# A change to a kernel

A Trainium2 kernel in raw Bass. Each change is traced through the code before it is run; then its result is given, and at the end why.

## The inputs

The reference program's inputs, by name, type and shape:

~~~text
x: float32 [16, 128, 256]
ctx_1024: float32 [16, 128, 256]
g_xattn: float32 [1]
g_ffn: float32 [1]
L0_xattn_ln_g: float32 [256]
L0_xattn_ln_b: float32 [256]
L0_xattn_cln_g: float32 [256]
L0_xattn_cln_b: float32 [256]
L0_xattn_Wq: float32 [256, 1024]
L0_xattn_Wkv: float32 [256, 128]
L0_xattn_Wo: float32 [1024, 256]
L0_xattn_Wff1: float32 [256, 2048]
L0_xattn_Wff2: float32 [1024, 256]
L0_ffn_gate_w: float32 [8, 256]
L0_ffn_up_w: float32 [8, 256, 256]
L0_ffn_up_b: float32 [8, 256]
L0_ffn_down_w: float32 [8, 256, 256]
L0_ffn_down_b: float32 [8, 256]
L0_ffn_sh_up_w: float32 [256, 256]
L0_ffn_sh_up_b: float32 [256]
L0_ffn_sh_down_w: float32 [256, 256]
L0_ffn_sh_down_b: float32 [256]
~~~

## The kernel

This version passes the check below. Parts that the changes do not touch are left out, as marked.

~~~python
from contextlib import ExitStack
import numpy as np
import concourse.bass as bass
from concourse import mybir
F32 = mybir.dt.float32
F32R = mybir.dt.float32r
I32 = mybir.dt.int32
ALU = mybir.AluOpType
ACT = mybir.ActivationFunctionType
AX = mybir.AxisListType
P = 128
NB, D = 16, 256
H, DH = 16, 64
FF = 1024
NE, HID = 8, 256
KT = D // P
NG = NB // 2
GT = 2 * P
# ... lines 19 to 54 left out
ST = 4 * P
TPS = ST // P
TILES = 2 * NB + NE - 1
WINDOW = 4
NWIN = (TILES + 1) // WINDOW
SHIFT = 3
# ... lines 61 to 66 left out
ROW = D + 2 * NE
AHEAD = 2 * GT + P
NTAB = 44
# ... lines 70 to 76 left out
def program(nc, x, ctx_in, g_xattn, g_ffn, ln_g, ln_b, cln_g, cln_b, Wq, Wkv, Wo, Wff1, Wff2,
            gate_w, up_w, up_b, down_w, down_b, sh_up_w, sh_up_b, sh_down_w, sh_down_b, out):
    stack = ExitStack()
    with stack:
        def sb(name, shape, dt=F32):
            return stack.enter_context(nc.sbuf_tensor(name, shape, dt))
        def sem(name):
            return stack.enter_context(nc.semaphore(name))
# ... lines 85 to 96 left out
        ones, before = gate_t[:, 4 * NE:4 * NE + P], gate_t[:, 4 * NE + P:4 * NE + 2 * P]
# ... lines 98 to 100 left out
        NROW = 5 + NE
        cols = sb("cols", [P, KT, NROW])
        gates_in = sb("gates_in", [P, 2])
        gates = sb("gates", [P, 2])
        xs_t = sb("xs", [P, 1024 + NB * D])
        slow_stage, xs = xs_t[:, 0:1024], xs_t[:, 1024:].rearrange("p (b n) -> p b n", n=D)
        ct = sb("ct", [P, 2, D])
        norm_probs = sb("norm_probs", [P, 2, 1024])
        xn = norm_probs[:, 0, :].rearrange("p (a n) -> p a n", a=4)
# ... lines 110 to 114 left out
        oT = [acts[:, 4096 + D * i:4096 + D * (i + 1)].rearrange("p (k n) -> p k n", k=2) for i in (0, 1)]
# ... lines 116 to 119 left out
        pr = norm_probs[:, 1, :].rearrange("p (s h n) -> p s h n", s=2, h=4)
        all_rows = pr.rearrange("p s h n -> p (s h n)")
        rows = all_rows[0:NROW, 0:D]
        down_rows, shared_rows = [all_rows[32:32 + NE, D * i:D * i + D] for i in range(2)]
# ... lines 124 to 139 left out
        rows_g = spare[:, 0:4 * ROW].rearrange("p (s n) -> p s n", s=4)
        routing = sb("routing", [P, 180])
        place_at = iter(range(0, 180, 2))
        def route(width, dt=F32):
            at = next(place_at)
            for _ in range(width // 2 - 1):
                next(place_at)
            t = routing[:, at:at + width]
            return t if dt == F32 else t.bitcast(dt)
        lgt = route(2 * NE).rearrange("p (t e) -> p t e", t=2)
        top = route(2 * NE).rearrange("p (t e) -> p t e", t=2)
        top_at = route(2 * NE, mybir.dt.uint32).rearrange("p (t e) -> p t e", t=2)
        top_e = route(4).rearrange("p (t c) -> p t c", t=2)
# ... lines 153 to 159 stand in the diff
        slot_f = route(4).rearrange("p (t c) -> p t c", t=2)
        slot = route(4, I32)
        taken = route(NE)
        iota_e = route(NE)
        token_step = route(2, I32)
        added = route(NE)
        lgT, lgT_last = xrow_last[0:NE, 0, 0:D], u1[0:NE, :]
        def pairs(rows, k):
            return rows[:, :, D:ROW].rearrange("p t (e k) -> p t e k", k=2)[:, :, :, k:k + 1].rearrange(
                "p t e k -> p t (e k)")
        tokens, tokens_last = [pairs(rows, 0).bitcast(I32) for rows in (xrow, xrow_last)]
        shared = weights[:, 0:2048].rearrange("p (m k n) -> p m k n", m=4, k=KT)
        experts = weights[:, 2048:]
        up_bias, down_bias = [acts[:, NE * D * i:NE * D * (i + 1)].bitcast(F32) for i in range(2)]
        y_biased = [slow_stage[:, 512 + D * i:512 + D * (i + 1)] for i in range(2)]
        biased = [u1, uf]
        consts = tf.rearrange("p k n -> p (k n)")
# ... lines 177 to 188 stand in the diff
        tile_e, tile_sum = [flat_ct[0:1, NTAB * (NE + i):NTAB * (NE + i + 1)] for i in range(2)]
        past = flat_ct[0:1, 10 * NTAB:10 * NTAB + NE]
# ... lines 191 to 198 stand in the diff
        xg = kz
        hs = ct
        hsT = [wkv, odd_h]
# ... lines 202 to 208 stand in the diff
        out_rows = out.rearrange("b p d -> (b p) d")
        bank = [stack.enter_context(nc.psum_tensor(f"bank{i}", [P, 512], F32)) for i in range(8)]
        sc_ps, t_ps, pv_ps, out_ps, mix_ps = bank[0:2], bank[2], bank[3], bank[4], bank[5:8]
        attended = pv_ps[:, 0:GT].rearrange("p (m n) -> p m n", m=2)
        up_ps, dn_ps = bank[0:4], [*bank[5:8], bank[4]]
# ... lines 214 to 287 left out
        tile_biased = sem("tile_biased")
        down_biased = sem("down_biased")
        tables_done = sem("tables_done")
        shares_done = sem("shares_done")
        turns_done = sem("turns_done")
        gathered = [sem(f"gathered{i}") for i in range(4)]
        gT_filled = sem("gT_filled")
        xgh_done = sem("xgh_done")
        xg_ready = sem("xg_ready")
        meta_ready = sem("meta_ready")
        tile_up_filled = sem("tile_up_filled")
        tile_silu_done = sem("tile_silu_done")
        hT_filled = sem("hT_filled")
        hTh_done = sem("hTh_done")
        hT_ready = sem("hT_ready")
        tile_down_filled = sem("tile_down_filled")
        y_copied = sem("y_copied")
        y_added = [sem(f"y_added{i}") for i in range(4)]
        up_filled = sem("up_filled")
# ... lines 307 to 312 stand in the diff
        written = sem("written")
        stored = sem("stored")
        block = stack.enter_context(nc.Block())
        def buffer(n):
            if n < NCA:
                i = n % NSTAGE
                return (stage[:, i, :] if i < 2 else spare[:, 0:1024] if i == 2 else slow_stage), i
            i = (3, 0, 1)[n - NCA]
            return (stage[:, i, :] if i < 2 else slow_stage), i
        park_src = stage[:, 0, :].rearrange("p (k n) -> p k n", k=4)
        park_parts = [stage[:, 1 - i, :].bitcast(F32R).rearrange("p (k n) -> p k n", k=4) for i in range(2)]
        def tile_loop(step):
            for t in range(-2, TILES + 3):
                step(t, t % 4)
        def runs(t):
            return 0 <= t < TILES
# ... lines 329 to 371 left out
        def halves(bank_ap, two):
            return bank_ap[:, :].rearrange("p (a n) -> p a n", a=two)
        @block.sync
        def _(sp):
# ... lines 376 to 422 left out
            for e in range(NE):
                first = sp.value_load(start_at[0:1, e:e + 1], min_val=0, max_val=PAD_ROW - AHEAD)
                sp.dma_start(slot_rows[bass.ds(first, AHEAD)].rearrange("(a p) n -> p a n", p=P),
                             pad_row.unsqueeze(1).broadcast_to((P, AHEAD // P, ROW))).then_inc(pads_stored, 16)
            pads = slot_rows[PAD_ROW:IDLE_ROW].rearrange("(a p) n -> p a n", p=P)
            sp.dma_start(pads[:, :, 0:D], pad_row[:, 0:D].unsqueeze(1).broadcast_to((P, NPAD, D))).then_inc(pads_stored, 16)
            for k in range(NPAD):
                sp.dma_start(pads[:, k, D:ROW], pad_pairs[k % 3].rearrange("p e k -> p (e k)")).then_inc(pads_stored, 16)
# ... lines 431 to 452 left out
            sp.dma_start(tiles_of(out, 0), xs[:, 0:TPS, :]).then_inc(written, 16)
            sp.wait_ge(tables_done, 1)
            sp.wait_ge(routed, 64 * (NG + 1))
            for t in range(TILES):
                if t >= 4:
                    sp.wait_ge(meta_ready, t - 3)
# ... lines 459 to 461 left out
        def _(pool):
# ... lines 463 to 490 left out
            def expert_lo(c):
                src, dst = expert_split(c)
                pool.wait_ge(ring_hi_done, c + 1)
                for m in range(2):
                    for k in range(KT):
                        done = pool.tensor_tensor(dst[:, 2 * m + 1, k], src[:, m, k], dst[:, 2 * m, k].bitcast(F32),
                                                  ALU.subtract)
                done.then_inc(ring_ready, 1)
            def send(rows, k):
                pool.indirect_dma_start(slot_rows[:, :], bass.IndirectOffsetOnAxis(ap=slot[:, k:k + 1], axis=0),
                                        rows[:, k // 2, :], None).then_inc(routed, 16)
            def iteration(g, first=False, last=False):
                for s in range(NU):
                    u = g * NU + s
                    pool.wait_ge(rden_done, u + 1)
                    pool.tensor_tensor(pr[:, s % 2], pr[:, s % 2],
                                       rden[:, s % 2, :].unsqueeze(2).broadcast_to((P, 4, P)),
                                       ALU.mult).then_inc(probs_ready, 1)
                    pool.wait_ge(uh_done, u + 1)
                    pool.tensor_tensor(uT[1][:, s % 2, :], uf[:, :], uT[0][:, s % 2, :].bitcast(F32),
                                       ALU.subtract).then_inc(u_ready, 1)
# ... lines 512 to 518 left out
                    if s == 5 and not first:
                        pool.wait_ge(routed, g * 64)
                        pool.tensor_tensor(tokens, tokens, token_step.unsqueeze(2).broadcast_to((P, 2, NE)), ALU.add
# ... lines 522 to 524 left out
                    if s in PARK_STEPS and not first and not last:
                        k = PARK_STEPS.index(s)
                        pool.wait_ge(park_hi, g * 4 + (k - 3))
                        pool.tensor_tensor(park_parts[1][:, k], park_src[:, k], park_parts[0][:, k].bitcast(F32),
                                           ALU.subtract).then_inc(park_lo, 1)
                    if s == 2 and last:
# ... lines 531 to 536 left out
                        pool.iota(pad_row[:, D:ROW].rearrange("p (e k) -> p e k", k=2)[:, :, 0].bitcast(I32), [[0, NE]],
                                  base=0, channel_multiplier=1)
                        for i, first_token in enumerate((P, NTOK + GT, NTOK + GT + P)):
                            pool.iota(pad_pairs[i][:, :, 0].bitcast(I32), [[0, NE]], base=first_token, channel_multiplier=1)
                        pool.memset(upto.rearrange("p e f -> p (e f)"), 1.0)
                        pool.iota(iota_tile, [[1, NTAB]], base=0, channel_multiplier=0, allow_small_or_imprecise_dtypes=True)
                        pool.iota(tokens_last, [[P, 2], [0, NE]], base=NTOK, channel_multiplier=1).then_inc(pad_done, 1)
                        pool.wait_ge(pad_done, 2)
                        pool.affine_select(out=upto, in_=upto, compare_op=ALU.is_ge, fill=0.0,
                                           base=0, pattern=[[1, NE], [-1, NE]], channel_multiplier=0).then_inc(pad_done, 1)
                    if s == 4 and last:
                        pool.wait_ge(pad_done, 3)
# ... lines 549 to 556 stand in the diff
                if not last:
                    transposed_lo(xnT, g * 2 + 4, xnT_ready)
                if first:
                    pool.memset(xrow[:, :, D:ROW], 0.0).then_inc(token_done, 1)
# ... lines 561 to 571 left out
            expert_lo(2)
# ... lines 573 to 577 left out
                send(xrow, k)
            pool.wait_ge(slots_done, NG + 1)
            for k in range(4):
                send(xrow_last, k)
# ... lines 582 to 606 stand in the diff
                                        ys[:, at:at + D], None, compute_op=ALU.add).then_inc(y_added[t % 4], 16)
            for i in range(4):
                pool.wait_ge(y_added[i], 16 * len(range(i, TILES, 4)) + 16)
        @block.scalar
        def _(act):
# ... lines 612 to 614 left out
            for i, v in enumerate((g_xattn, g_ffn)):
                act.dma_start(gates_in[:, i:i + 1], v.rearrange("(a n) -> a n", a=1).broadcast_to((P, 1))
                              ).then_inc(gates_loaded, 16)
            def transposed_hi(name, g, first, last, dst):
                act.wait_ge(mix_freed, mix_index(name, g, first, last) + 1)
                act.activation(dst[:, :, :], tf[:, :, :], ACT.Copy).then_inc(tfh_done, 1)
            def keys_hi(g, first, last):
# ... lines 622 to 625 left out
                act.activation(kvT[:, :], b[:, 0:GT], ACT.Copy).then_inc(kvT_done, 1)
                for a in range(2):
                    done = act.activation(kz[0][DH * a:DH * a + DH, :, a, :],
                                          b[0:DH, 0:GT].rearrange("p (b n) -> p b n", b=2), ACT.Copy, scale=DH ** -0.5)
                done.then_inc(kh_done, 1)
            def values_hi(g, first, last):
# ... lines 632 to 635 left out
                act.activation(vv[0][:, :, DH:2 * DH], turned_values(b), ACT.Copy).then_inc(vh_done, 1)
            def queries_hi(pair, g, first, last):
                b = mix_ps[mix_bank(f"QP{pair}", g, first, last)]
                act.wait_ge(mix_filled, mix_index(f"QP{pair}", g, first, last) + 1)
                act.activation(q[0][:, 2 * pair:2 * pair + 2, :], halves(b, 2), ACT.Copy).then_inc(qh_done, 1)
            def attended_hi(u, very_first):
# ... lines 642 to 644 left out
                act.activation(oT[0][:, :, :], attended, ACT.Copy).then_inc(oh_done, 1)
            def probs_hi(u, very_first):
# ... lines 647 to 649 left out
                act.activation(pT[0][:, :], t_ps[:, :], ACT.Copy).then_inc(pTh_done, 1)
            def iteration(g, first=False, last=False):
                for s in range(NU + 2):
                    u = g * NU + s
                    if 1 <= s <= NU:
# ... lines 655 to 657 left out
                        act.activation(uT[0][:, (s - 1) % 2, :], uf[:, :], ACT.Copy).then_inc(uh_done, 1)
# ... lines 659 to 662 left out
                    if s < NU:
# ... lines 664 to 668 left out
                        for h in range(4):
                            done = act.activation(pr[:, s % 2, h, :], sc_ps[s % 2][:, h * P:(h + 1) * P], ACT.Exp,
                                                  bias=nmax[:, s % 2, h:h + 1], accum_out=den[:, s % 2, h:h + 1])
# ... lines 672 to 685 left out
                    if s in PARK_STEPS and not first and not last:
                        k = PARK_STEPS.index(s)
                        act.wait_ge(stage_full[0], g * 32 + stage_value(8))
                        act.activation(park_parts[0][:, k], park_src[:, k], ACT.Copy).then_inc(park_hi, 1)
# ... lines 690 to 693 left out
                    if s == 5 and not first:
                        act.wait_ge(x1norm_done, g)
                        act.wait_ge(routed, g * 64)
                        act.activation(xrow[:, :, 0:D], xn[:, 0:2, :], ACT.Copy).then_inc(row_copied, 1)
# ... lines 698 to 701 left out
                    if s == 4 and not first:
                        act.wait_ge(mix_filled, mix_index("X1T", g, first, last) + 1)
                        act.activation(gates_in[:, 0:1], gates[:, 0:1], ACT.Copy)
# ... lines 705 to 713 left out
            def x1_hi(g, b):
                act.activation(xmT[0][:, :, bass.ds(g * GT, GT)], halves(b, KT), ACT.Copy).then_inc(xmh_done, 1)
# ... lines 716 to 718 left out
            def expert_hi(c):
                src, dst = expert_split(c)
                landed(act, NCA + c)
                act.activation(dst[:, 0::2], src, ACT.Copy).then_inc(ring_hi_done, 1)
            def split_hi(n):
                src, hi, _ = chunk_split(n)
                landed(act, n)
                act.activation(hi, src, ACT.Copy).then_inc(chunk_hi_done, 1)
# ... lines 727 to 741 left out
            with act.Fori(1, NG - 1) as g:
                iteration(g)
            iteration(NG - 1, last=True)
# ... lines 745 to 766 stand in the diff
                    if n >= RING:
# ... lines 768 to 786 stand in the diff
        def _(dve):
            def norm_step(call, k, lo, hi, g_ctx, g_x, g_x1, after):
                c = slice(lo, hi)
# ... lines 790 to 803 left out
                elif k == 3:
                    dve.tensor_tensor(mean[:, c], bn[:, c, 1], bn[:, c, 4], ALU.add)
                    dve.tensor_tensor(rt[:, c], bn[:, c, 1], bn[:, c, 4], ALU.subtract)
                    done = dve.tensor_tensor(var[:, c], bn[:, c, 2], bn[:, c, 5], ALU.add)
                elif k == 4:
                    done = dve.tensor_tensor(rt[:, c], rt[:, c], rt[:, c], ALU.mult)
                elif k == 5:
                    done = dve.scalar_tensor_tensor(var[:, c], rt[:, c], D / 4.0, var[:, c], ALU.mult, ALU.add)
                elif k == 6:
                    dve.tensor_scalar(mean[:, c], mean[:, c], 0.5, None, ALU.mult)
                    for at, a, b in ((slice(0, 2), 1.0, EPS), (slice(2, 4), 1.0 + EPS, EPS * EPS), (slice(4, 6), 1.0, EPS)):
                        if lo <= at.start < hi:
                            done = dve.tensor_scalar(var[:, at], var[:, at], a / D, b, ALU.mult, ALU.add)
                elif k == 7:
                    done = dve.tensor_scalar(ry[:, c].bitcast(I32), var[:, c].bitcast(I32), -0.5, float(RSQRT_GUESS),
                                             ALU.mult, ALU.add)
                elif k % 3 == 2:
                    done = dve.tensor_tensor(rt[:, c], ry[:, c], ry[:, c], ALU.mult)
                elif k % 3 == 0:
                    done = dve.scalar_tensor_tensor(rt[:, c], rt[:, c], -0.5, var[:, c], ALU.mult, ALU.mult)
                else:
                    done = dve.scalar_tensor_tensor(ry[:, c], rt[:, c], 1.5, ry[:, c], ALU.add, ALU.mult)
                done.then_inc(ln_step, 1)
            def norm_apply(call, tiles, dst, col, done):
                dve.wait_ge(ln_step, ln_base(call) + LN_STEPS)
                for i, t in enumerate(tiles):
                    last = dve.tensor_scalar(dst[:, i, :], t, mean[:, col + i:col + i + 1], ry[:, col + i:col + i + 1],
                                             ALU.subtract, ALU.mult)
                last.then_inc(done, 1)
            def x_tiles(g):
                return [xs[:, bass.ds(g * 2 + i, 1), :].rearrange("p a n -> p (a n)") for i in range(2)]
# ... lines 835 to 865 left out
            def values_lo(g, first, last, gn):
                b = mix_ps[mix_bank("V", g, first, last)]
                dve.wait_ge(vh_done, gn + 1)
                dve.tensor_tensor(vv[1][:, :, DH:2 * DH], turned_values(b), vv[0][:, :, DH:2 * DH].bitcast(F32),
                                  ALU.subtract).then_inc(mix_freed, 1)
            def queries_lo(pair, g, first, last, gn):
                b = mix_ps[mix_bank(f"QP{pair}", g, first, last)]
                dve.wait_ge(qh_done, gn * 4 + (pair + 1))
                dve.tensor_tensor(q[1][:, 2 * pair:2 * pair + 2, :], halves(b, 2),
                                  q[0][:, 2 * pair:2 * pair + 2, :].bitcast(F32), ALU.subtract).then_inc(mix_freed, 1)
            def early_lo(n):
                src, hi, lo = chunk_split(n)
                dve.wait_ge(chunk_hi_done, n)
                dve.tensor_tensor(lo, src, hi.bitcast(F32), ALU.subtract).then_inc(chunk_split_done[n], 1)
# ... lines 880 to 899 left out
            def first_lo(dst, count, ready):
                dve.wait_ge(tfh_done, count)
                dve.tensor_tensor(dst[1], tf[:, :, :], dst[0].bitcast(F32), ALU.subtract).then_inc(ready, 1)
# ... lines 903 to 909 left out
            dve.tensor_tensor(gw_t[:, 1], gate_cols, gw_t[:, 0].bitcast(F32), ALU.subtract).then_inc(gw_done, 1)
            dve.wait_ge(down_rows_in, 32)
            dve.tensor_tensor(down_rows, down_rows, shared_rows, ALU.add).then_inc(down_sums_done, 1)
# ... lines 913 to 922 left out
            def x1_lo(g, b):
                at = bass.ds(g * GT, GT)
# ... lines 925 to 1059 left out
            def best_experts(n):
                dve.wait_ge(route_step, n * ROUTE_STEPS + 1)
                dve.tensor_tensor(gap, top[:, :, 1], top[:, :, 0], ALU.subtract).then_inc(gap_done, 1)
# ... lines 1063 to 1068 left out
            def hot_choices(n):
                dve.wait_ge(route_step, n * ROUTE_STEPS + 3)
                dve.tensor_tensor(hot, top_e.unsqueeze(3).broadcast_to((P, 2, 2, NE)),
                                  iota_e.unsqueeze(1).unsqueeze(1).broadcast_to((P, 2, 2, NE)), ALU.is_equal
                                  ).then_inc(route_step, 1)
            def choose(n):
                dve.wait_ge(route_step, n * ROUTE_STEPS + 4)
                dve.tensor_tensor(chosen[:, 0:2 * NE].rearrange("p (t e) -> p t e", t=2), hot[:, :, 0, :], hot[:, :, 1, :],
                                  ALU.add).then_inc(chosen_done, 1)
            def choice_total(n):
                dve.wait_ge(gexp_done, n + 1)
                dve.tensor_scalar(total, second, 1.0, 1e-20, ALU.add, ALU.add).then_inc(route_step, 1)
# ... lines 1081 to 1083 left out
            def choice_weights(n):
                dve.wait_ge(route_step, n * ROUTE_STEPS + 6)
                dve.tensor_scalar(weight[:, :, 0], inverse, gates[:, 1:2], None, ALU.mult)
                dve.scalar_tensor_tensor(weight[:, :, 1], second, gates[:, 1:2], inverse, ALU.mult, ALU.mult
                                         ).then_inc(route_step, 1)
            def weight_parts(n):
                dve.wait_ge(route_step, n * ROUTE_STEPS + 7)
                dve.tensor_tensor(weight8, weight.unsqueeze(3).broadcast_to((P, 2, 2, NE)), hot, ALU.mult
                                  ).then_inc(route_step, 1)
            def weight_sums(n, rows):
                dve.wait_ge(route_step, n * ROUTE_STEPS + 8)
                dve.tensor_tensor(pairs(rows, 1), weight8[:, :, 0, :], weight8[:, :, 1, :], ALU.add).then_inc(route_step, 1)
            def token_ranks(b):
                dve.tensor_tensor(rank, b[:, 0:2 * NE].rearrange("p (t e) -> p t e", t=2),
                                  taken.unsqueeze(1).broadcast_to((P, 2, NE)), ALU.add)
                return dve.tensor_copy(added, b[:, 2 * NE:3 * NE])
            def slot_parts(n):
                dve.wait_ge(route_step, n * ROUTE_STEPS + 9)
                dve.tensor_tensor(taken, taken, added, ALU.add)
                dve.tensor_tensor(slots8, rank.unsqueeze(2).broadcast_to((P, 2, 2, NE)), hot, ALU.mult
                                  ).then_inc(route_step, 1)
            def slot_sums(n):
                dve.wait_ge(route_step, n * ROUTE_STEPS + 10)
                dve.tensor_reduce(slot_f, slots8, AX.X, ALU.add).then_inc(route_step, 1)
# ... lines 1108 to 1110 left out
            def residual(g):
                dve.wait_ge(wo_done, g * NU + NU)
                at = xs[:, bass.ds(g * 2, 2), :]
                dve.scalar_tensor_tensor(at, halves(out_ps, 2), gates[:, 0:1], at, ALU.mult, ALU.add
                                         ).then_inc(x1_done, 1)
            def window_shares():
                for k in range(WIN_TILES):
                    dve.memset(shares[:, k:k + 1], float(1 << (SHIFT * k)))
# ... lines 1119 to 1126 stand in the diff
            for g in range(2, NG):
                dve.wait_ge(x_in[g], 16)
            def counts_so_far(at):
                dve.scalar_tensor_tensor(hist[at][0:1, :], iota_e[0:1, :], -float(REGION), taken[0:1, :], ALU.mult, ALU.add)
# ... lines 1131 to 1135 left out
            counts_so_far(1)
            with dve.Fori(LATE_GROUPS + 1, NG - 1) as g:
                iteration(g)
            iteration(NG - 1, last=True)
# ... lines 1140 to 1146 stand in the diff
                    use = USE_DOWN[j] + pair
                    at = xs[:, TPS * j + 2 * pair:TPS * j + 2 * pair + 2, :]
                    dve.wait_ge(dn_filled, use)
                    dve.wait_ge(dn_freed, use)
                    dve.scalar_tensor_tensor(at, halves(dn_ps[use % 4], 2), gates[:, 1:2], at, ALU.mult, ALU.add
                                             ).then_inc(dn_freed, 1)
            links = 0
            def link(ins):
                nonlocal links
                links += 1
                ins.then_inc(table_step, 1)
                dve.wait_ge(table_step, links)
            def tables():
                link(dve.tensor_scalar(count_i.bitcast(I32), taken[0:1, :], P - 1.0, None, ALU.add))
                link(dve.tensor_scalar(count_t.bitcast(I32), count_i.bitcast(I32), 7, None, ALU.logical_shift_right))
                link(dve.scalar_tensor_tensor(ntiles, iota_e[0:1, :], -float(REGION // P), count_t.bitcast(I32),
                                              ALU.mult, ALU.add))
                dve.tensor_scalar(past, ntiles, -1.0, float(REGION // P), ALU.mult, ALU.add)
                link(dve.tensor_tensor(upto_n, upto, ntiles.unsqueeze(1).broadcast_to((1, NE, NE)), ALU.mult))
                link(dve.tensor_reduce(ends, upto_n, AX.X, ALU.add))
                link(dve.tensor_tensor(tile_cmp, iota_tile.unsqueeze(2).broadcast_to((1, NTAB, NE)),
                                       ends.unsqueeze(1).broadcast_to((1, NTAB, NE)), ALU.is_ge))
                link(dve.tensor_reduce(tile_e, tile_cmp[:, :, 0:NE - 1], AX.X, ALU.add))
                link(dve.tensor_tensor(tile_cmp, tile_cmp, past.unsqueeze(1).broadcast_to((1, NTAB, NE)), ALU.mult))
                link(dve.tensor_reduce(tile_sum, tile_cmp, AX.X, ALU.add))
                dve.tensor_tensor(tile_row, iota_tile, tile_sum, ALU.add).then_inc(tables_done, 1)
            def window_table():
                for half in range(2):
                    at = WINDOW * half
                    done = dve.tensor_tensor(
                        by_window[:, :, at:at + WINDOW],
                        tile_e[:, at:at + WINDOW * NWIN].rearrange("p (w k) -> p w k", k=WINDOW),
                        shares[:, at:at + WINDOW].unsqueeze(1).broadcast_to((1, NWIN, WINDOW)), ALU.mult)
                link(done)
                link(dve.tensor_reduce(window_f, by_window, AX.X, ALU.add))
                dve.tensor_copy(window, window_f).then_inc(tables_done, 1)
# ... lines 1183 to 1202 stand in the diff
            for k in range(LN_STEPS):
                norm_step(NG + 1, k, 4, 6, None, None, g, (x1norm_done, g))
            norm_apply(NG + 1, x_tiles(g), xrow_last[:, :, 0:D], 4, x1norm_done)
# ... lines 1206 to 1211 stand in the diff
            link(take_logits(g, gl))
            best_logits(g)
            best_experts(g)
# ... lines 1215 to 1223 left out
            token_ranks(gl[:, GT + 2 * NE:]).then_inc(dn_freed, 1)
            dve.wait_ge(dn_freed, USE_GL + 1)
            slot_parts(g)
# ... lines 1227 to 1239 stand in the diff
            experts_of = None
            def tile_step(t, c):
# ... lines 1242 to 1280 stand in the diff
            tile_loop(tile_step)
        @block.tensor
        def _(pe):
            def matmul3(ps, wts, mov, first, last):
# ... lines 1285 to 1298 left out
            def norm_T(name, g, first, last, gn):
# ... lines 1300 to 1302 left out
                transposes(b, xn[:, 0:2] if isx else xn[:, 2:4]).then_inc(mix_filled, 1)
# ... lines 1304 to 1326 left out
            def logits(b, g):
                for k in range(KT):
                    done = matmul3(b[:, 0:GT], [w[k] for w in gw],
                                   [t[:, k, bass.ds(g * GT, GT)] for t in xmT], k == 0, k == KT - 1)
# ... lines 1331 to 1354 left out
            def project(u, s, last_of_group):
                at = out_ps[:, (s % 2) * D:(s % 2 + 1) * D]
# ... lines 1357 to 1366 left out
            def iteration(g, first=False, last=False):
# ... lines 1368 to 1386 left out
                def hidden(s):
# ... lines 1388 to 1390 left out
                    for i in range(2):
                        if i == 1 and s >= 2:
                            attend(u - 2, s, first and s == 2)
                        for k in range(KT):
                            at = slice(i * FF + s * P, i * FF + (s + 1) * P)
# ... lines 1396 to 1398 left out
                for s in range(NU + 2):
# ... lines 1400 to 1412 left out
                    if s == 4 and not first:
                        b = mix("X1T", g, first, last)
                        pe.wait_ge(x1norm_done, g)
                        transposes(b, xn[:, 0:2]).then_inc(mix_filled, 1)
# ... lines 1417 to 1438 left out
                    if 1 <= s <= NU:
# ... lines 1440 to 1443 left out
                        for b in range(2):
                            for n, w in enumerate(wf2):
                                pe.matmul(out_ps[:, b * D:(b + 1) * D], uT[0][:, (s - 1) % 2, b * P:(b + 1) * P],
# ... lines 1447 to 1449 left out
                        for b in range(2):
                            done = pe.matmul(out_ps[:, b * D:(b + 1) * D], uT[1][:, (s - 1) % 2, b * P:(b + 1) * P],
# ... lines 1452 to 1471 left out
            for k in range(KT):
                done = pe.transpose(bank[0][:, k * NROW:(k + 1) * NROW], rows[:, k * P:(k + 1) * P],
# ... lines 1474 to 1496 left out
            def shared_up(j, parts=((0, 0), (0, 1), (1, 0), (1, 1))):
                for m, k in parts:
                    if j >= 2 and k == 0:
                        pe.wait_ge(silu_done, (j - 2) * KT + m + 1)
                    done = matmul3(up_ps[2 * (j % 2) + m][:, :], [shared[:, a, k, m * P:(m + 1) * P] for a in range(2)],
                                   [t[:, k, j * ST:(j + 1) * ST] for t in xmT], k == 0, k == KT - 1)
# ... lines 1503 to 1509 stand in the diff
                    for k in range(KT):
                        done = matmul3(b, [hh[:, j % 2, a, k, t * P:(t + 1) * P] for a in range(2)],
                                       [shared[:, 2 + a, k, 0:D] for a in range(2)], k == 0, k == KT - 1)
                    if t % 2 == 1:
                        done.then_inc(dn_filled, 1)
            def expert_w(e):
                def w(m, k, at, n):
                    return experts[:, bass.ds(e * 2048 + ((m * KT + k) * HID + at), n)]
# ... lines 1518 to 1543 left out
            experts_of = None
            def tile_step(t, c):
                nonlocal experts_of
                w, k = divmod(max(t - 2, 0), WINDOW)
# ... lines 1548 to 1570 stand in the diff
                    done.then_inc(tile_up_filled, 1)
                if runs(t + 2):
                    g = (t + 2) % 4
                    pe.wait_ge(gathered[g], 16 * ((t + 2) // 4 + 1))
                    b = bank[c % 2]
                    for kt in range(KT):
                        done = pe.transpose(b[:, kt * P:(kt + 1) * P], rows_g[:, g, kt * P:(kt + 1) * P], ident[:, :])
                    done.then_inc(gT_filled, 1)
                if runs(t - 1):
                    pe.wait_ge(tile_silu_done, t)
                    b = bank[4 + (c + 1) % 2]
                    for kt in range(KT):
                        done = pe.transpose(b[:, kt * P:(kt + 1) * P], hs[:, (c + 1) % 2, kt * P:(kt + 1) * P], ident[:, :])
                    done.then_inc(hT_filled, 1)
                if runs(t - 2):
# ... lines 1586 to 1593 stand in the diff
                    done.then_inc(tile_down_filled, 1)
            tile_loop(tile_step)
_INS = ["x", "ctx_1024", "g_xattn", "g_ffn", "L0_xattn_ln_g", "L0_xattn_ln_b", "L0_xattn_cln_g", "L0_xattn_cln_b",
        "L0_xattn_Wq", "L0_xattn_Wkv", "L0_xattn_Wo", "L0_xattn_Wff1", "L0_xattn_Wff2", "L0_ffn_gate_w",
        "L0_ffn_up_w", "L0_ffn_up_b", "L0_ffn_down_w", "L0_ffn_down_b", "L0_ffn_sh_up_w", "L0_ffn_sh_up_b",
        "L0_ffn_sh_down_w", "L0_ffn_sh_down_b"]
def kernel(**inputs):
# ... lines 1601 to 1608 left out
    args.append(nc.dram_tensor("out_x", (4 + NB, P, D), F32, kind="ExternalOutput").ap())
# ... lines 1610 to 1612 left out
~~~

## The check

Each version is built for the chip and then run in the instruction-level simulator with its race detector on. The run must end, and the outputs must be finite and agree with the reference within bounds. A version can fail by a data race, a semaphore race, a deadlock, NaN or inf, wrong values, a read of memory that it has not written, or a refusal by the build. The simulator fills memory that was never written with NaN and refuses most reads of bytes that still belong to an earlier tile.

## Change 1, to the kernel above

~~~diff
--- before.py
+++ after.py
@@ -153,7 +153,8 @@
         hot = route(4 * NE).rearrange("p (t c e) -> p t c e", t=2, c=2)
         gap, second, total, inverse = [route(2) for _ in range(4)]
         weight = route(4).rearrange("p (t c) -> p t c", t=2)
-        hist = [route(NE), route(NE)]
+        hist_t = route(2 * NE).rearrange("p (k e) -> p k e", k=2)
+        hist = [hist_t[:, k, :] for k in range(2)]
         weight8 = routing[:, 0:4 * NE].rearrange("p (t c e) -> p t c e", t=2, c=2)
         rank = route(2 * NE).rearrange("p (t e) -> p t e", t=2)
         slots8 = routing[:, 0:4 * NE].rearrange("p (t c e) -> p t c e", t=2, c=2)
@@ -177,12 +178,12 @@
         pad_row = consts[:, 0:ROW]
         window = consts[0:1, 272:272 + NWIN].bitcast(I32)
         tile_row = consts[0:1, 282:282 + NTAB].bitcast(I32)
-        turn = consts[0:1, 326:326 + NTAB].bitcast(I32)
         iota_tile = consts[0:1, 370:370 + NTAB]
         upto = consts[0:1, 414:414 + NE * NE].rearrange("p (e f) -> p e f", e=NE)
         start_at = consts[0:1, 478:478 + NE].bitcast(I32)
         shares = consts[0:1, 486:486 + WIN_TILES]
-        late, early = consts[0:1, 494:494 + NE], consts[0:1, 502:502 + NE]
+        late_early = consts[0:1, 494:494 + 2 * NE].rearrange("p (k e) -> p k e", k=2)
+        late, early = [late_early[:, k, :] for k in range(2)]
         meta = th[:, 0:2 * TILES].rearrange("p (t n) -> p t n", n=2)
         flat_ct = ct.rearrange("p a n -> p (a n)")
         tile_cmp = flat_ct[0:1, 0:NTAB * NE].rearrange("p (t e) -> p t e", e=NE)
@@ -191,8 +192,11 @@
         ends, ntiles = slots8[0:1, 1, 0, :], slots8[0:1, 1, 1, :]
         by_window = flat_ct[0:1, 0:WIN_TILES * NWIN].rearrange("p (w k) -> p w k", k=WIN_TILES)
         by_expert = slow_stage[0:1, 0:NTAB * (NE - 1)].rearrange("p (t e) -> p t e", e=NE - 1)
-        turn_f, floor_0, floor_1, shared_turn = [slow_stage[0:1, 320 + 48 * i:320 + 48 * i + (NE if i else NTAB)]
-                                                 for i in range(4)]
+        turn_f = slow_stage[0:1, 320:320 + NTAB]
+        turn_code = consts[0:1, 326:326 + NTAB].bitcast(I32)
+        floor, near = [slow_stage[0:1, 368 + 16 * i:368 + 16 * (i + 1)].rearrange("p (k e) -> p k e", k=2) for i in range(2)]
+        far, code = [slow_stage[0:1, 400 + 8 * i:408 + 8 * i] for i in range(2)]
+        turns = [slow_stage[0:1, 416 + 48 * i:416 + 48 * i + NTAB].bitcast(I32) for i in range(2)]
         count_i, count_t = slots8[0:1, 0, 0, :], slots8[0:1, 0, 1, :]
         window_f = routing[0:1, 0:NWIN]
         upto_n = flat_ct[0:1, 0:NE * NE].rearrange("p (e f) -> p e f", e=NE)
@@ -202,7 +206,7 @@
         pad_pairs = [flat_ct[:, 2 * NE * i:2 * NE * (i + 1)].rearrange("p (e k) -> p e k", k=2) for i in range(3)]
         ys = norm_probs.rearrange("p a n -> p (a n)")
         hh = q_t.rearrange("p a m n -> p (a m n)").rearrange("p (s a m n) -> p s a m n", s=2, a=2, m=KT)
-        hf = xn.rearrange("p a n -> p (a n)").rearrange("p (m n) -> p m n", m=KT)
+        hf = norm_probs.rearrange("p s (m n) -> p s m n", m=KT)
         slot_rows = nc.dram_tensor("slot_rows", (IDLE_ROW + 4 * P, ROW), F32).ap()
         parked = nc.dram_tensor("parked", (NE - PARK_FROM, P, 4, KT * HID), F32).ap()
         bias_copy = nc.dram_tensor("bias_copy", (2, NE, D), F32).ap()
@@ -307,6 +311,7 @@
         silu_done = sem("silu_done")
         hh_done = sem("hh_done")
         h_ready = sem("h_ready")
+        last_h_ready = sem("last_h_ready")
         dn_filled = sem("dn_filled")
         gl_filled = sem("gl_filled")
         dn_freed = sem("dn_freed")
@@ -549,8 +554,8 @@
                         for i in range(4):
                             r = slice(32 * i, 32 * i + 32)
                             pool.dma_start(out[0, r, :], pad_row[r, 0:D]).then_inc(y_added[i], 16)
-                    if s in (5, 6) and last:
-                        expert_lo(s - 5)
+                    if s in (4, 5) and last:
+                        expert_lo(s - 4)
                     if first:
                         for n in CHUNK_SLOT.get(s, []):
                             split_lo(n)
@@ -582,25 +587,30 @@
             def store_tiles(j):
                 pool.wait_ge(dn_freed, USE_DOWN[j] + 2)
                 pool.dma_start(tiles_of(out, j), xs[:, TPS * j:TPS * j + TPS, :]).then_inc(stored, 16)
+            for m in range(KT):
+                step = TPS - 1
+                pool.wait_ge(hh_done, step * KT + m + 1)
+                pool.tensor_tensor(hh[:, step % 2, 1, m, :], hf[:, step % 2, m, :], hh[:, step % 2, 0, m, :].bitcast(F32),
+                                   ALU.subtract).then_inc(last_h_ready, 1)
             for j in range(1, TPS):
                 store_tiles(j)
             pool.wait_ge(written, 16)
             pool.wait_ge(stored, 16 * (TPS - 1))
             for t in range(TILES):
-                pool.wait_ge(y_copied, t + 1)
                 if t == 1:
                     pool.wait_ge(turns_done, 1)
                 if t >= 1:
-                    due = pool.value_load(turn[0:1, t:t + 1], min_val=0, max_val=16)
+                    due_1, due_2 = [pool.value_load(turns[i][0:1, t:t + 1], min_val=0, max_val=16) for i in range(2)]
                 if t >= 3:
                     pool.wait_ge(y_added[(t - 3) % 4], 16 * ((t - 3) // 4) + 32)
                 if t >= 2:
-                    pool.wait_ge(y_added[(t - 2) % 4], due + (16 * ((t - 2) // 4) + 16))
+                    pool.wait_ge(y_added[(t - 2) % 4], due_2 + (16 * ((t - 2) // 4) + 16))
                 if t >= 1:
-                    pool.wait_ge(y_added[(t - 1) % 4], due + (16 * ((t - 1) // 4) + 16))
+                    pool.wait_ge(y_added[(t - 1) % 4], due_1 + (16 * ((t - 1) // 4) + 16))
                 else:
                     for i in range(4):
                         pool.wait_ge(y_added[i], 16)
+                pool.wait_ge(y_copied, t + 1)
                 pool.sem_inc(send_steps, 1)
                 at = (t % RING) * D
                 pool.indirect_dma_start(out_rows, bass.IndirectOffsetOnAxis(ap=meta[:, t, 0:1].bitcast(I32), axis=0),
@@ -745,22 +755,29 @@
             def hidden_hi(step):
                 for m in range(KT):
                     act.wait_ge(up_filled, step * KT + m + 1)
-                    if step > 0:
-                        act.wait_ge(h_ready, step * KT + m - KT + 1)
-                    act.activation(hf[:, m, :], up_ps[2 * (step % 2) + m][:, :], ACT.Silu, bias=cols[:, m, 4:5]
+                    if step >= 2:
+                        act.wait_ge(h_ready, (step - 2) * KT + m + 1)
+                    act.activation(hf[:, step % 2, m, :], up_ps[2 * (step % 2) + m][:, :], ACT.Silu, bias=cols[:, m, 4:5]
                                    ).then_inc(silu_done, 1)
                     act.wait_ge(silu_done, step * KT + m + 1)
                     if m == 0 and step >= 2:
                         act.wait_ge(dn_filled, USE_DOWN[step - 2] + 1)
-                    act.activation(hh[:, step % 2, 0, m, :], hf[:, m, :], ACT.Copy).then_inc(hh_done, 1)
+                    act.activation(hh[:, step % 2, 0, m, :], hf[:, step % 2, m, :], ACT.Copy).then_inc(hh_done, 1)
             hidden_hi(0)
+            hidden_hi(1)
             act.wait_ge(dn_filled, USE_X1T + 1)
             x1_hi(NG - 1, dn_ps[USE_X1T % 4])
-            hidden_hi(1)
             second_exp(NG - 1)
             hidden_hi(2)
             hidden_hi(3)
             def tile_step(t, c):
+                if runs(t + 2):
+                    act.wait_ge(gT_filled, t + 3)
+                    act.activation(xg[0][:, c % 2], halves(bank[c % 2], 4)[:, 0:2, :], ACT.Copy).then_inc(xgh_done, 1)
+                if runs(t - 1):
+                    act.wait_ge(hT_filled, t)
+                    act.activation(hsT[0][(c + 1) % 2][:, :, :], halves(bank[4 + (c + 1) % 2], 4)[:, 0:2, :], ACT.Copy
+                                   ).then_inc(hTh_done, 1)
                 if runs(t - 3):
                     n = t - 3
                     act.wait_ge(down_biased, n + 1)
@@ -768,19 +785,8 @@
                         act.wait_ge(y_added[n % 4], 16 * (n // 4))
                     act.activation(ys[:, (n % RING) * D:(n % RING) * D + D], y_biased[(c + 1) % 2], ACT.Copy,
                                    scale=meta[:, n, 1:2]).then_inc(y_copied, 1)
-                if runs(t + 2):
-                    act.wait_ge(gT_filled, t + 3)
-                    act.activation(xg[0][:, c % 2], halves(bank[c % 2], 4)[:, 0:2, :], ACT.Copy).then_inc(xgh_done, 1)
-                if runs(t - 1):
-                    act.wait_ge(hT_filled, t)
-                    if t >= 3:
-                        act.wait_ge(tile_down_filled, t - 2)
-                    act.activation(hsT[0][(c + 1) % 2][:, :, :], halves(bank[4 + (c + 1) % 2], 4)[:, 0:2, :], ACT.Copy
-                                   ).then_inc(hTh_done, 1)
                 if runs(t):
                     act.wait_ge(tile_biased, t + 1)
-                    if t >= 2:
-                        act.wait_ge(hT_filled, t - 1)
                     act.activation(hs[:, c % 2, :], biased[c % 2][:, :], ACT.Silu).then_inc(tile_silu_done, 1)
             tile_loop(tile_step)
         @block.vector
@@ -1119,8 +1125,6 @@
                 dve.tensor_scalar(late, hist[0][0:1, :], -1.0, float(P), ALU.mult, ALU.add)
                 dve.tensor_scalar(early, hist[1][0:1, :], -1.0, 2.0 * P, ALU.mult, ALU.add).then_inc(shares_done, 1)
                 dve.wait_ge(shares_done, 1)
-                dve.tensor_tensor(early, early, late, ALU.max).then_inc(shares_done, 1)
-                dve.wait_ge(shares_done, 2)
             dve.wait_ge(gates_done, 1)
             iteration(0, first=True)
             dve.sem_inc(slots_done, 1)
@@ -1140,7 +1144,7 @@
             def hidden_lo(step, ms=(0, 1)):
                 for m in ms:
                     dve.wait_ge(hh_done, step * KT + m + 1)
-                    dve.tensor_tensor(hh[:, step % 2, 1, m, :], hf[:, m, :], hh[:, step % 2, 0, m, :].bitcast(F32),
+                    dve.tensor_tensor(hh[:, step % 2, 1, m, :], hf[:, step % 2, m, :], hh[:, step % 2, 0, m, :].bitcast(F32),
                                       ALU.subtract).then_inc(h_ready, 1)
             def add_shared(j, pairs_of=(0, 1)):
                 for pair in pairs_of:
@@ -1183,20 +1187,29 @@
             def turn_table(part):
                 if part == 0:
                     dve.wait_ge(ring_ready, NPOS)
-                    link(dve.tensor_scalar(floor_0, ntiles, -float(P), 2.0 * P, ALU.mult, ALU.add))
-                    dve.scalar_tensor_tensor(floor_1, floor_0, -float(P), hist[1][0:1, :], ALU.add, ALU.add)
-                    link(dve.tensor_tensor(floor_0, floor_0, hist[0][0:1, :], ALU.add))
-                    link(dve.tensor_tensor(floor_0, floor_0, floor_1, ALU.max))
-                    link(dve.tensor_tensor(late[:, 1:], early[:, 1:], floor_0[:, 0:NE - 1], ALU.max))
-                    link(dve.tensor_scalar(shared_turn[:, 1:], late[:, 1:], 0.0, 16.0, ALU.is_gt, ALU.mult))
+                    link(dve.tensor_scalar(far, ntiles, -float(P), float(P), ALU.mult, ALU.add))
+                    link(dve.tensor_tensor(floor, hist_t[0:1], far.unsqueeze(1).broadcast_to((1, 2, NE)), ALU.add))
+                    dve.tensor_tensor(near[:, :, 0:NE - 1], floor[:, :, 0:NE - 1], late_early[:, :, 1:], ALU.max)
+                    link(dve.scalar_tensor_tensor(far[:, 0:NE - 1], floor[:, 0, 0:NE - 1], float(P), late[:, 1:],
+                                                  ALU.add, ALU.max))
+                    link(dve.tensor_scalar(near, near, 0.0, 2.0, ALU.is_gt, ALU.mult))
+                    link(dve.scalar_tensor_tensor(code[:, 0:NE - 1], far[:, 0:NE - 1], 0.0, near[:, 0, 0:NE - 1],
+                                                  ALU.is_gt, ALU.add))
+                    link(dve.scalar_tensor_tensor(code[:, 0:NE - 1], near[:, 1, 0:NE - 1], 2.0, code[:, 0:NE - 1],
+                                                  ALU.mult, ALU.add))
                 elif part == 1:
                     link(dve.tensor_tensor(by_expert, iota_tile.unsqueeze(2).broadcast_to((1, NTAB, NE - 1)),
                                            ends[:, 0:NE - 1].unsqueeze(1).broadcast_to((1, NTAB, NE - 1)), ALU.is_equal))
                     link(dve.tensor_tensor(by_expert, by_expert,
-                                           shared_turn[:, 1:].unsqueeze(1).broadcast_to((1, NTAB, NE - 1)), ALU.mult))
+                                           code[:, 0:NE - 1].unsqueeze(1).broadcast_to((1, NTAB, NE - 1)), ALU.mult))
                 else:
                     link(dve.tensor_reduce(turn_f, by_expert, AX.X, ALU.max))
-                    dve.tensor_copy(turn, turn_f).then_inc(turns_done, 1)
+                    link(dve.tensor_copy(turn_code, turn_f))
+                    dve.tensor_scalar(turns[0], turn_code, 3, 16, ALU.logical_shift_left, ALU.bitwise_and)
+                    dve.tensor_scalar(turns[1], turn_code, 4, 16, ALU.logical_shift_left, ALU.bitwise_and)
+                    link(dve.tensor_scalar(turn_f.bitcast(I32), turn_code, 2, 16, ALU.logical_shift_left, ALU.bitwise_and))
+                    dve.tensor_tensor(turns[1][:, 1:], turns[1][:, 1:], turn_f.bitcast(I32)[:, 0:NTAB - 1], ALU.bitwise_or
+                                      ).then_inc(turns_done, 1)
             g = NG - 1
             residual(g)
             dve.wait_ge(x1_done, NG)
@@ -1206,6 +1219,7 @@
             hidden_lo(0)
             dve.wait_ge(dn_filled, USE_X1T + 1)
             x1_lo(g, dn_ps[USE_X1T % 4]).then_inc(dn_freed, 1)
+            hidden_lo(1)
             gl = dn_ps[USE_GL % 4]
             dve.wait_ge(gl_filled, 1)
             dve.tensor_copy(lgT_last, gl[0:NE, 0:GT]).then_inc(lgt_done, 1)
@@ -1227,13 +1241,11 @@
             slot_sums(g)
             dve.wait_ge(routed, 64 * NG)
             slot_numbers(g)
-            hidden_lo(1)
+            add_shared(0)
+            hidden_lo(2)
             dve.wait_ge(pad_done, 3)
             dve.wait_ge(pads_stored, 16 * (NE + 1 + NPAD))
             tables()
-            hidden_lo(2)
-            add_shared(0)
-            hidden_lo(3)
             add_shared(1)
             window_table()
             add_shared(2)
@@ -1242,39 +1254,42 @@
                 nonlocal experts_of
                 w, k = divmod(max(t - 2, 0), WINDOW)
                 k += min(t - 2, 0)
-                if t == -2:
-                    dve.wait_ge(tables_done, 2)
-                if t == -2 or t > 2 and k == 0:
+                def pick_meta(n, at):
+                    e = dve.snap((experts_of >> (SHIFT * at)) & (NE - 1))
+                    dve.tensor_copy(meta[:, n, :], rows_g[:, n % 4, bass.ds(e * 2 + D, 2)]).then_inc(meta_ready, 1)
+                if t > 2 and k == 0:
                     experts_of = dve.value_load(window[0:1, w:w + 1])
                 if t == 0:
                     dve.wait_ge(bias_in, 32)
                 if runs(t):
                     e = dve.snap((experts_of >> (SHIFT * (k + 2))) & (NE - 1))
                     dve.wait_ge(tile_up_filled, t + 1)
-                    if t >= 2:
-                        dve.wait_ge(tile_silu_done, t - 1)
                     dve.tensor_tensor(biased[c % 2][:, :], bank[2 + c % 2][:, 0:HID], up_bias[:, bass.ds(e * HID, HID)],
                                       ALU.add).then_inc(tile_biased, 1)
                 if runs(t + 2):
                     dve.wait_ge(xgh_done, t + 3)
                     dve.tensor_tensor(xg[1][:, c % 2], halves(bank[c % 2], 4)[:, 0:2, :], xg[0][:, c % 2].bitcast(F32),
                                       ALU.subtract).then_inc(xg_ready, 1)
-                if t < 0:
-                    add_shared(3, (t + 2,))
-                if t in (0, 1, 2):
-                    turn_table(t)
                 if runs(t - 1):
                     dve.wait_ge(hTh_done, t)
                     dve.tensor_tensor(hsT[1][(c + 1) % 2][:, :, :], halves(bank[4 + (c + 1) % 2], 4)[:, 0:2, :],
                                       hsT[0][(c + 1) % 2][:, :, :].bitcast(F32), ALU.subtract).then_inc(hT_ready, 1)
-                if runs(t + 2):
-                    e = dve.snap((experts_of >> (SHIFT * (k + 4))) & (NE - 1))
-                    dve.tensor_copy(meta[:, t + 2, :], rows_g[:, (c + 2) % 4, bass.ds(e * 2 + D, 2)]
-                                    ).then_inc(meta_ready, 1)
+                if t < 0:
+                    add_shared(3, (t + 2,))
+                if t == -1:
+                    turn_table(0)
+                    dve.wait_ge(tables_done, 2)
+                    experts_of = dve.value_load(window[0:1, 0:1])
+                    for n in range(2):
+                        pick_meta(n, n)
+                if t in (0, 1):
+                    turn_table(t + 1)
+                if t >= 0 and runs(t + 2):
+                    pick_meta(t + 2, k + 4)
                 if runs(t - 2):
                     e = dve.snap((experts_of >> (SHIFT * k)) & (NE - 1))
                     dve.wait_ge(tile_down_filled, t - 1)
-                    if t >= 4:
+                    if t > TILES:
                         dve.wait_ge(y_copied, t - 3)
                     dve.tensor_tensor(y_biased[c % 2], bank[6 + c % 2][:, 0:D], down_bias[:, bass.ds(e * D, D)],
                                       ALU.add).then_inc(down_biased, 1)
@@ -1503,7 +1518,10 @@
                     if k == KT - 1:
                         done.then_inc(up_filled, 1)
             def shared_down(j, tiles=range(TPS)):
-                pe.wait_ge(h_ready, KT * j + KT)
+                if j < TPS - 1:
+                    pe.wait_ge(h_ready, KT * j + KT)
+                else:
+                    pe.wait_ge(last_h_ready, KT)
                 for t in tiles:
                     use = USE_DOWN[j] + t // 2
                     b = (down_bank(use) if t % 2 == 0 else dn_ps[use % 4])[:, t % 2 * D:t % 2 * D + D]
@@ -1548,23 +1566,24 @@
                 k += min(t - 2, 0)
                 if t == -2:
                     pe.wait_ge(silu_done, KT * (TPS - 1))
+                if t == -1:
+                    pe.wait_ge(tables_done, 2)
+                    experts_of = pe.value_load(window[0:1, 0:1])
                 if t in (-1, 0):
                     shared_down(3, (t + 3,))
                 if t == 0:
-                    pe.wait_ge(tables_done, 2)
                     pe.wait_ge(silu_done, KT * TPS)
                     pe.wait_ge(ring_ready, NPOS)
                     pe.wait_ge(weights_in, 16 * (NE - PARK_FROM))
                 if t in (1, 2):
                     pe.wait_ge(dn_freed, USE_DOWN[3] if t == 1 else NUSE)
-                if t == 0 or t > 2 and k == 0:
+                if t > 2 and k == 0:
                     experts_of = pe.value_load(window[0:1, w:w + 1])
                 if runs(t):
                     e = pe.snap((experts_of >> (SHIFT * (k + 2))) & (NE - 1))
                     b = bank[2 + c % 2][:, 0:HID]
-                    if t >= 2:
-                        pe.wait_ge(tile_biased, t - 1)
-                    pe.wait_ge(xg_ready, t + 1)
+                    if t < 3:
+                        pe.wait_ge(xg_ready, t + 1)
                     for kt in range(KT):
                         done = matmul3(b, [x[:, c % 2, kt, :] for x in xg], [expert_w(e)(a, kt, 0, HID) for a in range(2)],
                                        kt == 0, kt == KT - 1)
@@ -1586,8 +1605,6 @@
                     e = pe.snap((experts_of >> (SHIFT * k)) & (NE - 1))
                     b = bank[6 + c % 2][:, 0:D]
                     pe.wait_ge(hT_ready, t - 1)
-                    if t >= 4:
-                        pe.wait_ge(down_biased, t - 3)
                     for kt in range(KT):
                         done = matmul3(b, [x[c % 2][:, kt, :] for x in hsT],
                                        [expert_w(e)(2 + a, kt, 0, D) for a in range(2)], kt == 0, kt == KT - 1)
~~~

### Trace

1. Hunks in order.
 - `hist` becomes two slices of one `hist_t`.
 - `late_early` and `turn_code` reuse `consts` columns. `floor`, `near`, `far`, `code`, `turns` sit in `slow_stage` 368 to 508.
 - `hf` covers both halves of `norm_probs`. Semaphore `last_h_ready` is new.
 - Pool: `expert_lo` at s 4, 5; step-3 hidden low parts; separate `due_1`, `due_2`; `y_copied` wait moved later.
 - ScalarE: `hidden_hi` waits two steps back, `hidden_hi(1)` precedes `x1_hi`, `tile_step` is reordered and loses two waits.
 - VectorE: the max in `window_shares` goes, the turn table is new, `hidden_lo` and `add_shared` move, `tile_step` loses waits.
 - TensorE: `shared_down(3)` waits on `last_h_ready`, the window load moves to t = -1, three waits go or shrink.

2. Layout. `route(16)` takes the same columns as two `route(8)` calls, so later offsets stay. `by_expert` ends at 44*7 = 308, `turn_f` is 320:364, `floor` 368:384, `near` 384:400, `far` 400:408, `code` 408:416, `turns` 416:460 and 464:508. `y_biased` starts at 512. No overlap.

3. Does the turn table read unwritten bytes? `near[:, :, 0:NE - 1]` is written, then `tensor_scalar(near, near, ...)` reads column 7 too. Those bytes are in `slow_stage`, which `buffer` uses whole as a weight chunk; `wait_ge(ring_ready, NPOS)` comes first, so they hold weights. Column 7 is never used later. The read is defined.

4. Turn values. `near` is 0 or 2, so `code` = far + 2*near0 + 4*near1, at most 7. `<<3 & 16` picks bit 1, `<<4 & 16` bit 0, `<<2 & 16` bit 2. The last is moved one tile later into `turns[1]`.
 near0 = 0 means `hist[0]` of e is at most P(n-1) and `hist[0]` of e+1 at least P: last tile of e and first of e+1 are disjoint. near1 does this for last against second tile, hence the shift. far does it for second last against first.
 Could `ALU.max` lose a bit when several experts share an end? An expert with n = 0 gives floor = hist + P > 0, so code 7, and the maximum is 7. With n[e+1] = 1, far = hist + P > 0, so tile t waits for t-2 as well. A part-filled single tile sets late; a part-filled second tile sets early. Every needed wait is encoded.

5. The chain of links. `near` is unlinked but the linked `far` follows it; `turns[0]` and `turns[1]` precede a linked operation, and the OR increments `turns_done`. `turn_f` is overwritten only after the linked copy to `turn_code`. Shift then mask is all int32, and SBUF operands are legal.

6. Pool adds. At t = 1 Pool waits `turns_done` before the loads. Each `y_added[i]` has one add in flight, since t-3 is always awaited in full, so tile t-4 on the same semaphore was awaited at t-1. No wait has two possible fillers.

7. `hf`, `hh` and the shared pipeline. `hidden_hi(2)` waits `h_ready` 1, 2 and `hidden_hi(3)` 3, 4, which `hidden_lo(0)` and `hidden_lo(1)` supply. Slot 1 is `pr`: its last readers are the TensorE transposes of the last iteration, ahead of `up_filled` in TensorE order.
 Pool writes `hh` slot 1 low after `hh_done` 7, 8. ScalarE before that waits `dn_filled, USE_DOWN[1] + 1`. `gl_filled` is separate, so a use after GL is full when `dn_filled` reaches its index, and +1 covers both pairs. `shared_down(1)` has thus finished reading. `ys` overwrites slot 1 only after tile down results, which follow TensorE's `last_h_ready` wait.

8. Removed TensorE wait `tile_biased`: up t writes `bank[2 + c % 2]`, last read for t-2. At step t-1 TensorE waited `tile_silu_done, t - 1`, which follows that bias. Removed `down_biased, t - 3`: at step t it waits `hT_ready, t - 1`, from VectorE step t-1, after VectorE's bias of tile t-4 at step t-2. Both are implied.

9. `xg_ready` is awaited only for t < 3. For t = 3, TensorE at step 2 waited `hT_ready, 1`, produced at VectorE step 1, where the new order puts `xg[1]` of tile 3 before `hsT[1]` of tile 0. For t = 20, step 19 waits `hT_ready` 18, from VectorE step 18, after `xg_ready` 21. The same chain protects `bank[c % 2]`, which is refilled after up t.

10. Removed ScalarE waits. `hsT[0]` for tile t-1 replaces tile t-3, read by down at TensorE step t-1; `hT_filled, t` comes from step t, and the Trainium skill says matmuls start and complete in program order. `hs` for t replaces t-2, transposed at step t-1; `hT_filled, t` covers it.

11. Removed VectorE waits. `biased` t against the silu of t-2: `tile_up_filled, t + 1` follows TensorE's silu wait at step t-1. `y_biased` for tile t-2 against the copy of t-4: that copy is in ScalarE step t-1, and `hTh_done, t` is ScalarE step t, a queue the Trainium skill calls strict FIFO. At t = TILES + 1 there is no `hTh_done` wait, and `if t > TILES` keeps the explicit one. The edge is covered.

12. Metadata. At t = -1 tiles 0 and 1 use positions 0 and 1, after `xgh_done` 2, hence after both gathers. At t = 0, k = -2, so position 2 for tile 2; at t = 5, k = 3, position 7 for tile 7; at t = 6 the new window gives k = 0, position 4 for tile 8. `meta_ready` increments keep their order, and gather 4 waits for the first. Window reads on TensorE and VectorE follow `tables_done` 2.

13. Cycles in the loop? ScalarE step t waits TensorE step t. TensorE step t waits VectorE of t-1 or earlier and silu t-1. VectorE step t waits TensorE and ScalarE of step t. Silu t waits VectorE's first operation of step t. No ring forms. At t = -1 VectorE waits for `ring_ready`, produced by Pool before its sends after the last iteration.

14. Moves that meet left-out lines. `hidden_hi(1)` before `x1_hi` requires `shared_up(1)` ahead of the last logits on TensorE; those lines are not printed. `expert_lo(0)` at s = 4 needs `expert_hi(0)` not to depend on Pool's s = 5; not printed either. Pool at s = 4 already waits for `uh_done`, which ScalarE does at its s = 5, so some lag is tolerated. Neither shows a fault in printed code.

15. Weighing. Every removed wait has a printed chain, and the new table is consistent. The riskiest new access is TensorE's read of `xg[1]` for t ≥ 3, closed by `hT_ready` after the VectorE reordering. What is left is a possible deadlock from an unseen order. The forecast is that the version passes.

Verdict before the run: it passes the check (chance of passing: 77 in 100).

### Result

The version passed the check. It also gave the right result on a Trainium2 chip.

## Why change 1 passed

A near version failed with a data race:

~~~text
RaceCondition: Single-core race (core 0)
WRITE(xs) without proper synchronization with prior op READ(xs) which is Activation instruction #838, but this WRITE is only synchronized with Activation instructions through #837.
Prior Instruction I-3347 : ACT Activation wait:S[y_added0]>=144 out=[dt.float32@norm_probs_set+1024:[[2048, 128], [1, 256]]] in=[dt.float32@xs_set+512:[[5120, 128], [1, 256]], 0, dt.float32@th_set+73:[[256, 128], [1, 1]], 0] func=ActivationFunctionType.Copy  update:S[y_copied]++1
[cut]
~~~

From that version to this one:

~~~diff
--- before.py
+++ after.py
@@ -1290,4 +1290,6 @@
                     e = dve.snap((experts_of >> (SHIFT * k)) & (NE - 1))
                     dve.wait_ge(tile_down_filled, t - 1)
+                    if t > TILES:
+                        dve.wait_ge(y_copied, t - 3)
                     dve.tensor_tensor(y_biased[c % 2], bank[6 + c % 2][:, 0:D], down_bias[:, bass.ds(e * D, D)],
                                       ALU.add).then_inc(down_biased, 1)
~~~

The weakest place is the reuse of `y_biased`, two buffers filled by VectorE and emptied by ScalarE's scaled copy. The change narrows VectorE's `wait_ge(y_copied, t - 3)` from `t >= 4` to `t > TILES`.

With TILES = 2*16 + 8 - 1 = 39, steps 4 to 39 still run `dve.wait_ge(hTh_done, t)`. That increment comes from ScalarE's step t, one step after the copy of tile t-4 on the same in-order queue. At t = 40 `runs(t - 1)` is false, so this wait vanishes, while `runs(t - 2)` still writes tile 38 into `y_biased[0]`. Only the retained `y_copied` wait, value 37, orders that write after the copy of tile 36.

The near version lacks exactly those two lines. Its message names the copy of tile 36: `y_added0` >= 144 is 16*(36//4), `th_set+73` is column 1 of entry 36, and `xs_set+512` is `y_biased[0]`. VectorE is synchronized through #837 and the copy is #838. Likely #837 is step 39's `hsT[0]` activation, now placed just before that copy.

The deciding rule, that a reused buffer needs an ordering edge from its last reader, comes from the message; the edge itself comes from the code.

The trace in hindsight. The forecast was right. Step 11 decided it: it derived the `hTh_done` chain and named the last trip that writes `y_biased`, where only `if t > TILES` remains.

Step 13 is false in "VectorE step t waits TensorE and ScalarE of step t". At t = -1, `add_shared(3, (1,))` waits for the `dn_filled` of tile 3, which TensorE issues in step 0. No cycle follows, because nothing that TensorE waits for before that `shared_down` comes from VectorE's work after its `dn_filled` wait.

Step 13's "produced by Pool before its sends", step 7's "last readers" and step 14's two order questions rested on left-out lines. The pass settles that none of these orders deadlocks or races in the simulator; the chip run gave right results.

To carry over. When a direct buffer-reuse wait is replaced by an implied chain through another semaphore, run the loop's drain trips and check that the chain's wait still executes on each trip that writes the buffer.
